# A change to a kernel

A Trainium2 kernel in raw Bass. Each change is traced through the code before it is run; then its result is given, and at the end why.

## The inputs

The reference program's inputs, by name, type and shape:

~~~text
L0_attn_x: float32 [4, 1024, 512]
L0_attn_conv_w: float32 [512, 1, 4]
L0_attn_conv_b: float32 [512]
L0_attn_xproj_w: float32 [160, 512]
L0_attn_dtproj_w: float32 [512, 128]
L0_attn_dtproj_b: float32 [512]
L0_attn_A_log: float32 [512, 16]
L0_attn_D_skip: float32 [512]
L0_ffn_Wg1: float32 [8, 512]
L0_ffn_Wg2: float32 [8, 8]
L0_ffn_Wup: float32 [8, 256, 512]
L0_ffn_bup: float32 [8, 256]
L0_ffn_Wdown: float32 [8, 512, 256]
L0_ffn_bdown: float32 [8, 512]
L0_c: float32 [4, 512]
L0_wmod: float32 [512, 3072]
~~~

## The kernel

This version passes the check below. Parts that the changes do not touch are left out, as marked.

~~~python
import concourse.bass as bass
from concourse import mybir
from contextlib import ExitStack
from collections import Counter
T, D, NS, NC = 4096, 512, 16, 8
CT, FT = 512, 256
NE, NM = 8, 16
NF = 2 * NC
W = 4 * NS
NDA, NDB, NG = 2, 4, 3
NH, NWD = 3, 3
LAG = 6
F0 = 24
EMPTIED = {"rows": ("mod", "mod"), "gbrows": ("gbcp", "gb0"), "tr": ("hm", "hm"),
           "bcp": ("bct", "bct"), "ct": ("ctm", "ctm"), "dtp": ("dtt", "dtt"), "dz": ("m", "m"),
           "ftr": ("fev", "fev"), "r1": ("r12", "tg"), "r2": ("r22", "lg"), "r5": ("r52", "stt"),
           "flip": ("acc", "acc")}
ATTENTION = {
    "ldx": -5, "sta": (7, 9, 11, 13), "nma": 15, "stb": (17, 19, 21, 23), "rsa": 25, "pad": 19, "xn": (27, 29, 29, 31), "tr": (31, 35, 39, 43),
    "hm": (33, 37, 41, 45), "u3": (35, 39, 43, 47), "hc": 47, "ldxp": 47, "lddt": 65, "bcp": 61, "bcq": (63, 67, 69),
    "bct": 71, "bw": 73, "ct": 73, "ctm": 75, "dtp": 71, "dtq": (75, 77, 79), "dtt": 81, "ug": (83, 85, 87, 89),
    "dz": (89, 93, 97, 101), "ab": (91, 95, 99, 103), "m": (91, 95, 99, 103), "ex": (93, 97, 101, 105), "ln": 107,
    "del": (109, 113, 117, 121), "du": (111, 115, 119, 123), "ud": (113, 117, 121, 125)}
TAPS = [(37, 0, 2, None), (41, 0, 1, None), (45, 1, 2, None), (47, 0, 0, 45), (49, 2, 2, None), (51, 1, 1, 49),
        (53, 3, 2, None), (55, 2, 1, 53), (57, 1, 0, None), (59, 3, 1, 57), (61, 2, 0, None), (63, 3, 0, 61)]
ROUTER = {
# ... lines 27 to 35 left out
PAIR = {"sr": -4, "wd": -4, "up": (0, 2), "th": (4, 4), "ys": (4, 4), "t1": (6, 6), "g": (8, 10), "dn": (12, 14),
        "to": (16, 16), "fin": (18, 18), "out": (20, 20), "gbl": 18, "xa": 22}
FAST = {"sr": -4, "wd": -4, "up": (0, 2), "th": (4, 4), "ys": (4, 4), "t1": (4, 4), "g": (6, 8), "dn": (10, 10),
        "to": (16, 16), "fin": (18, 18), "out": (20, 20), "gbl": 18, "xa": 22}
PAIRS = [49 + 8 * p for p in range(16)]
FAST_PAIRS = [49 + 6 * p for p in range(16)]
TAIL_PAIRS = [49 + 8 * p for p in range(16)]
FIRST = ((7, ("gbclamp",)), (17, ("rows", 4)), (19, ("mod", 4)), (21, ("rows", 3)), (23, ("mod", 3)), (25, ("late",)),
         (27, ("bdh",)), (29, ("bdl",)),
         (41, ("xa", 1, 0)), (41, ("xa", 1, 1)), (43, ("xa", 2, 1)), (45, ("gbl", 0)))
SKIP0 = ((2, 6), (3, 8), (0, 14), (1, 18))
SKIP = ((2, 0), (3, 6), (0, 14), (1, 18))
def attention_places(c):
    at = []
    for what, places in ATTENTION.items():
        if what == "ldx" and c < 2:
            continue
        if what == "bcq" or what == "dtq":
            at += [(h, (what, c, kk + 1)) for kk, h in enumerate(places)]
        elif isinstance(places, tuple):
            at += [(h, (what, c, dt)) for dt, h in enumerate(places)]
        else:
            at.append((places, (what, c)))
    for h, dt, tap, scaled in TAPS:
        at += [(h, ("conv", c, dt, tap))] if scaled is None else [(scaled, ("cvs", c, dt, tap)), (h, ("cva", c, dt, tap))]
    return at
def router_places(cs):
    at = []
    for what, places in ROUTER["even" if cs % 2 == 0 else "last" if cs // 2 == NC - 2 else "odd"].items():
        if isinstance(places, tuple):
            at += [(h, (what, cs, i)) for i, h in enumerate(places)]
        else:
            at.append((places, (what, cs)))
    return at
def ffn_places(cs, p):
    c, odd = divmod(cs, 2)
    pair = FAST if c == NC - 2 else PAIR
    b = (FAST_PAIRS if c == NC - 2 else TAIL_PAIRS if c == NC - 1 else PAIRS)[NE * odd + p]
    at = [(b + pair["sr"], ("sr", cs, p)), (b + pair["wd"], ("wd", cs, p))]
    for what in ("up", "th", "ys", "t1", "g"):
        at += [(b + h, (what, cs, 2 * p + i)) for i, h in enumerate(pair[what])]
    for i, h in enumerate(pair["dn"]):
        at += [(b + h, ("dn", cs, 2 * p + i, 0)), (b + h, ("dn", cs, 2 * p + i, 1))]
    if p == NE - 1:
        for what in ("to", "fin", "out"):
            at += [(b + h, (what, cs, j)) for j, h in enumerate(pair[what])]
        if odd and c % 2 and c < NC - 1:
            at.append((b + pair["gbl"], ("gbl", c // 2 + 1)))
        if c + 2 + odd < NC:
            at.append((b + pair["xa"], ("xa", c + 2 + odd, odd)))
    return at
# ... lines 87 to 99 left out
def schedule():
    places = {}
    def place(h, task):
        places.setdefault(h, []).append(task)
    for dt in range(4):
# ... lines 105 to 108 left out
    for h, task in FIRST:
# ... lines 110 to 115 left out
            place(8 * i - 3, ("wu", i))
    for c in range(1, NC):
        for h, task in attention_places(c):
            place(2 * W * (c - 1) + h, task)
    for cs in range(NF):
        for h, task in router_places(cs):
            place(2 * W * (cs // 2 + 1) + h, task)
    for cs in range(NF):
        for p in range(NE):
            for h, task in ffn_places(cs, p):
                place(2 * W * (cs // 2 + 1) + h, task)
    for c in range(0, NC, 2):
        for n in range(NS):
            place(2 * W * c + 8 * n + 11, ("st", c, n))
    turns, sums = {}, {}
    for i in range(W * NC):
        c, n, j = i // W, i // 4 % NS, i % 4
        turns.setdefault(i + LAG, []).append(("flip", c, n, j))
    for c in range(NC):
        for j, h in SKIP if c else SKIP0:
            turns.setdefault(W * c + h // 2, []).append(("flip", c, -1, j))
    for s, flips in turns.items():
        sums[s + 1] = [("acc", *k) for _, *k in flips]
    def unit(i):
        return i // W, i // 4 % NS, i % 4
    order = head()
# ... lines 142 to 155 left out
def adaln_kernel(nc, x, pvec, alog, ct, wmod, xpT, dtT, wg1T, wg2T, wupT, bup, wdT, bdn, out):
    f32, f32r, u32 = mybir.dt.float32, mybir.dt.float32r, mybir.dt.uint32
    ALU, ACT = mybir.AluOpType, mybir.ActivationFunctionType
    EPS = 1e-5
    ctx = ExitStack()
    with ctx:
        def sb(name, shape, dt=f32):
            return ctx.enter_context(nc.sbuf_tensor(name, shape, dt))
        ACC = sb("ACC", [128, 10, D])
        U = sb("U", [128, 4, CT])
        DELP = sb("DELP", [128, 2, 4, CT + 3])
        DEL = DELP[:, :, :, 3:CT + 3]
        DU = sb("DU", [128, 2, 4, CT])
        BR = sb("BR", [128, 2, CT])
        DB = sb("DB", [128, NDB, CT])
        H = sb("H", [128, NH, 4, CT])
        G = sb("G", [128, NG, FT])
        TY = sb("TY", [128, 4 * FT])
        XT = sb("XT", [128, 4 * D])
        XH = XT[:, 0:4 * FT]
        TO = XT[:, 4 * FT:4 * D].rearrange("p (j d) -> p j d", j=2)
        TH = TY[:, 0:2 * FT].rearrange("p (s t) -> p s t", s=2)
        YS = TY[:, 2 * FT:4 * FT].rearrange("p (s t) -> p s t", s=2)
        SR = sb("SR", [128, 2, FT])
        H2H = sb("H2H", [128, 2, 4, FT], f32r)
        H2L = sb("H2L", [128, 2, 4, FT], f32r)
        WUH = sb("WUH", [128, 4, 2048], f32r)
        WUL = sb("WUL", [128, 4, 2048], f32r)
        WD = sb("WD", [128, NWD, 2, D])
        GB = sb("GB", [128, D])
        PV = sb("PV", [128, 4, 7])
        BUP = sb("BUP", [128, NM])
        BUPH = sb("BUPH", [128, NM])
        AN = sb("AN", [128, 4, NS])
        MOD = sb("MOD", [128, 5, 4, 4])
        DGA = sb("DGA", [128, 4, 4])
        WG1 = sb("WG1", [128, 4, NE])
        WG2 = sb("WG2", [NE, NE])
        BDN = sb("BDN", [96, D], f32r)
        ID = sb("ID", [128, 128])
        ONE = sb("ONE", [128, 1])
        MH = sb("MH", [128, 4])
        IO = sb("IO", [128, 104])
        CTM = sb("CTM", [128, 2, 4, NS])
        ST = sb("ST", [128, NS, 4])
        HC = sb("HC", [128, 4, 3])
        ABS, AMV, ARS, ANM = [sb(f"NA{i}", [128, 4, k]) for i, k in enumerate((6, 2, 1, 1))]
        ASM, ANG, ASQ = [sb(f"NB{i}", [128, 4]) for i in range(3)]
        FSM, FNG, FSQ = [sb(f"NG{i}", [128, 2]) for i in range(3)]
        FRS, FNM = [sb(f"NF{i}", [128, 2, 1]) for i in range(2)]
        JUNK = sb("JUNK", [128, 3, D])
        LG = sb("LG", [128, 2, NE])
        MX = sb("MX", [128, 2, NE])
        IX = sb("IX", [128, 2, NE], u32)
        IXF = sb("IXF", [128, 2, NE])
        RS = sb("RS", [128, 4, 2])
        DM, PE1, P1, P2 = [RS[:, i] for i in range(4)]
        S1 = sb("S1", [128, 2, 104])
        S2 = sb("S2", [128, 2, 104])
        SHI = sb("SHI", [128, 2, NE], f32r)
        STT = sb("STT", [104, FT])
        STR = sb("STR", [96, FT], f32r)
        XN2 = XH.rearrange("p (j d) -> p j d", j=2)
        H2F = XH.rearrange("p (j d t) -> p d j t", j=2, d=4)
        HHV, HLV = [[z[:, h].rearrange("p d (j t) -> p d j t", j=2) for h in range(2)] for z in (H2H, H2L)]
        WS = [XH, TY[:]]
        TG, SCT, BDX = STT[0:NE], STT[96:96 + NE], XT[0:96, 4 * FT:4 * FT + D]
        banks = [ctx.enter_context(nc.psum_tensor(f"pb{i}", [128, 512], f32)) for i in range(8)]
        DA, DN = banks[0:2], banks[6:8]
        bscr = nc.dram_tensor("bscr", [NC, NS, CT], f32).ap()
        sscr = nc.dram_tensor("sscr", [2 * NC, NE, FT], f32).ap()
        gscr = nc.dram_tensor("gscr", [4, D], f32).ap()
# ... lines 228 to 231 left out
        CTX = H[:, 1, 3, 0:16].rearrange("p (k b) -> p k b", k=4)
        SC = ST[:, 12:16]
        MT1, MT2 = H[:, 1, 3, 32:48], H[:, 1, 3, 48:64]
        WD0 = WD[:, 0:2].rearrange("p r k d -> p (r k) d")
        WM = [WD0, H[:, 2], XT[:].rearrange("p (k d) -> p k d", k=4), WD0, DEL[:, 1], DU[:, 1]]
# ... lines 237 to 239 left out
        nth, tally = {}, Counter()
        for task in order:
# ... lines 242 to 244 left out
        bank_of, freed = {}, {}
        held, last = {b: None for b in range(2, 8)}, {b: -1 for b in range(2, 8)}
        for task in order:
# ... lines 248 to 253 left out
        S = {}
        for name in ("id0", "id", "one", "mh", "io", "sc0", "sc", "an0", "an", "buph", "modp", "mod",
# ... lines 256 to 264 left out
            S[name] = ctx.enter_context(nc.semaphore(f"s_{name}"))
        def work_bank(eng, task):
            past = freed[task]
            if past is not None:
                sem = next(sem for done, sem in EMPTIED.values() if done == past[0])
                eng.wait_ge(S[sem], nth[past] * (2 if sem in ("fev", "stt") else 1))
            return banks[bank_of[task]]
        def tap_done(eng, c, dt, tap):
            sem = "conv" if ("conv", c, dt, tap) in nth else "cva"
            eng.wait_ge(S[sem], nth[sem, c, dt, tap])
        def up_of(m):
            return banks[5][:, m % 2 * FT:m % 2 * FT + FT]
        def acc_tile(c, j):
            return ACC[:, 2 * (c % 2) + j] if j < 2 else ACC[:, 4 + 2 * (c % 3) + j - 2]
        def shift(g, dt, c):
            return MOD[:, g, dt, c // 2:c // 2 + 1]
        def par(dt, k):
            return PV[:, dt, k:k + 1]
        def xn_of(c):
            return DU[:, c % 2]
        def hm_of(c):
            return DELP[:, c % 2]
        def xp_of(c):
            return xn_of(c)[:, 0:2].rearrange("p k t -> p (k t)")[:, 0:640].rearrange("p (k e) -> p k e", k=4)
        def bct_of(c):
            return xn_of(c)[0:32, 2]
        def dtt_of(c):
            return xn_of(c)[:, 3]
        def slot(c, n, q):
            return (c * NS + n) * 4 + q
        block = ctx.enter_context(nc.Block())
        @block.sync
        def _(eng):
            for task in order:
                what, *k = task
                if what == "begin":
                    eng.dma_start(CTX, ct).then_inc(S["d_ctx"], 16)
                    eng.dma_start(DU[:, 0], x_v[0]).then_inc(S["d_x"], 16)
                    eng.dma_start(PV[:], pvec).then_inc(S["d_pv"], 16)
                    eng.dma_start(WM[1], wm_v[1]).then_inc(S["d_wm1"], 16)
                    eng.dma_start(WM[0], wm_v[0]).then_inc(S["d_wm0"], 16)
                    eng.dma_start(AN[:], alog).then_inc(S["d_alog"], 16)
                    eng.dma_start(WM[2], wm_v[2]).then_inc(S["d_wm2"], 16)
                elif what == "ldb":
# ... lines 309 to 311 left out
                elif what == "ldc":
# ... lines 313 to 319 left out
                    for r in (0, 32, 64):
                        eng.dma_start(BDX[r:r + NE], bdn).then_inc(S["d_bdn"], 16)
                elif what == "ldx":
                    c = k[0]
                    if c == 1:
                        eng.wait_ge(S["gbp"], 1)
                    else:
                        eng.wait_ge(S["dbu"], slot(c - 2, NS - 1, 3) + 1)
                    eng.dma_start(xn_of(c), x_v[c]).then_inc(S["d_x"], 16)
                elif what == "ldxp":
                    eng.wait_ge(S["tr"], nth["tr", k[0], 3])
                    eng.dma_start(xp_of(k[0]), xpT.rearrange("(k p) e -> p k e", p=128)).then_inc(S["d_xp"], 16)
                elif what == "lddt":
# ... lines 333 to 336 left out
                    if c % 2 == 0:
                        eng.wait_ge(S["hc"], c // 2 + 1)
                    eng.dma_start(DEL[:, c % 2, 3], dtT).then_inc(S["d_dtp"], 16)
                elif what == "bw":
                    eng.wait_ge(S["bct"], k[0] + 1)
                    eng.dma_start(bscr[k[0]], bct_of(k[0])[0:16, :]).then_inc(S["d_bw"], 16)
                elif what == "br":
                    c, n = k
                    if n == 0:
                        eng.wait_ge(S["d_bw"], 16 * (c + 1))
                    if c * NS + n >= 2:
                        eng.wait_ge(S["dbu"], slot(c, n - 2, 3) + 1)
                    eng.dma_start(BR[:, n % 2], bscr[c, n:n + 1, :].to_broadcast([128, CT])).then_inc(
                        S[f"d_br{n % 2}"], 16)
                elif what == "xa":
                    c, h = k
                    t = (4 + 2 * (c % 3)) if h else 2 * (c % 2)
                    if (c, h) == (2, 1):
                        eng.wait_ge(S["d_gs"], 16)
                    if c >= 2 + h:
# ... lines 357 to 362 left out
                elif what == "gbl":
# ... lines 364 to 366 left out
                    else:
                        eng.wait_ge(S["to"], 8 * b)
                    eng.dma_start(GB[:], gscr[b:b + 1, :].to_broadcast([128, D])).then_inc(S["d_gb"], 16)
                elif what == "wu":
                    i = k[0]
# ... lines 372 to 409 left out
        def _(eng):
            for task in order:
# ... lines 412 to 474 left out
                elif what == "del" and k[0]:
                    c, dt = k
                    eng.wait_ge(S["m"], nth["m", c, dt])
                    eng.wait_ge(S["ln"], 4 * c + dt + 1)
                    eng.tensor_tensor(DEL[:, c % 2, dt], DEL[:, c % 2, dt], xn_of(c)[:, dt], ALU.add).then_inc(
                        S["del"], 1)
                elif what == "du" and k[0]:
                    c, dt = k
                    eng.wait_ge(S["ug"], nth["ug", c, dt])
                    eng.wait_ge(S["del"], nth["del", c, dt])
                    eng.tensor_tensor(DU[:, c % 2, dt], DEL[:, c % 2, dt], U[:, dt], ALU.mult).then_inc(S["du"], 1)
                elif what == "hl":
                    cs, i = k
# ... lines 488 to 491 left out
                    eng.tensor_tensor(HLV[cs % 2][:, d], H2F[:, d], HHV[cs % 2][:, d].bitcast(f32),
                                      ALU.subtract).then_inc(S["hl"], 1)
                elif what == "wlo":
                    i, half = k
                    kk, h = divmod(i, 2)
                    sl = slice(h * 1024 + half * 512, h * 1024 + half * 512 + 512)
                    eng.wait_ge(S["whi"], i + 1)
                    eng.tensor_tensor(WUL[:, kk, sl], WS[h][:, half * 512:half * 512 + 512], WUH[:, kk, sl].bitcast(f32),
                                      ALU.subtract).then_inc(S["wlo"], 1)
                elif what == "sel1":
                    cs = k[0]
                    if cs == 0:
                        eng.wait_ge(S["io"], 5)
                    else:
                        eng.wait_ge(S["r5"], cs)
                    eng.wait_ge(S["rt"], 9 * cs + 8)
                    for j in range(2):
                        eng.tensor_scalar(S1[:, j], IO[:], IXF[:, j, 0:1], P1[:, j:j + 1], ALU.is_equal,
                                          ALU.mult).then_inc(S["sel"], 1)
                elif what == "sel2":
                    cs = k[0]
                    eng.wait_ge(S["rt"], 9 * cs + 9)
                    for j in range(2):
                        eng.tensor_scalar(S2[:, j], IO[:], IXF[:, j, 1:2], P2[:, j:j + 1], ALU.is_equal,
                                          ALU.mult).then_inc(S["sel"], 1)
                    eng.wait_ge(S["sel"], 7 * cs + 4)
                    eng.tensor_tensor(S1[:], S1[:], S2[:], ALU.add).then_inc(S["sel"], 1)
                    eng.wait_ge(S["sel"], 7 * cs + 5)
                    eng.tensor_copy(SHI[:], S1[:, :, 0:NE]).then_inc(S["sel"], 1)
                    eng.wait_ge(S["sel"], 7 * cs + 6)
                    eng.tensor_tensor(S1[:, :, 32:32 + NE], S1[:, :, 0:NE], SHI[:].bitcast(f32), ALU.subtract).then_inc(
                        S["sel"], 1)
                elif what == "dbu":
                    c, n, q = k
                    i = slot(c, n, q)
                    if n == 0:
                        eng.wait_ge(S["du"], nth["du", c, q])
                    if q == 0:
                        eng.wait_ge(S[f"d_br{n % 2}"], 16 * ((c * NS + n) // 2 + 1))
                    if i >= NDB:
                        eng.wait_ge(S["scan"], i - NDB + 1)
                    eng.tensor_tensor(DB[:, i % NDB], DU[:, c % 2, q], BR[:, n % 2], ALU.mult).then_inc(S["dbu"], 1)
                elif what == "frs":
                    cs = k[0]
                    eng.wait_ge(S["fsq"], 2 * (cs + 1))
                    eng.tensor_scalar(FRS[:, :, 0], FSQ[:], 1.0 / D, EPS, ALU.mult, ALU.add).then_inc(S["frs"], 1)
                    eng.wait_ge(S["frs"], 3 * cs + 1)
                    eng.tensor_tensor(FRS[:, :, 0], FRS[:, :, 0], MH[:, 0:2], ALU.pow).then_inc(S["frs"], 1)
                    eng.wait_ge(S["frs"], 3 * cs + 2)
                    eng.tensor_tensor(FNM[:, :, 0], FNG[:], FRS[:, :, 0], ALU.mult).then_inc(S["frs"], 1)
                elif what == "g":
                    cs, m = k
# ... lines 544 to 546 left out
                    if i >= NG:
                        eng.wait_ge(S["dn1"], i - NG + 1)
                    eng.tensor_tensor(G[:, i % NG], TH[:, m % 2], YS[:, m % 2], ALU.mult).then_inc(S["g"], 1)
                elif what == "fin":
                    cs, j = k
                    acc = acc_tile(cs // 2, 2 * (cs % 2) + j)
                    eng.wait_ge(S["to"], nth["to", cs, j])
                    eng.tensor_tensor(acc, acc, TO[:, j], ALU.add).then_inc(S["fin"], 1)
        @block.scalar
        def _(eng):
            squares = []
            def square_out(eng, sem):
                if len(squares) >= 3:
                    old = squares[-3]
                    eng.wait_ge(S[old], squares[:-2].count(old))
                squares.append(sem)
                return JUNK[:, (len(squares) - 1) % 3]
            for task in order:
                what, *k = task
                if what == "begin":
                    eng.wait_ge(S["d_ctx"], 16)
                    eng.activation(SC, CTX, ACT.Tanh, scale=0.5).then_inc(S["sc0"], 1)
                elif what == "decay":
                    eng.wait_ge(S["d_alog"], 16)
                    eng.activation(AN[:], AN[:], ACT.Exp).then_inc(S["an0"], 1)
                elif what == "gbcp":
                    eng.wait_ge(S["gbp"], 1)
                    eng.activation(GR0, banks[bank_of["gbrows",]][0:4, :], ACT.Copy).then_inc(S["gb0"], 1)
                elif what == "sta" and k[0]:
                    c, j = k
                    if j == 0:
                        eng.wait_ge(S["d_x"], 16 * (c + 1))
                    eng.activation(xn_of(c)[:, j], xn_of(c)[:, j], ACT.Copy, accum_out=ASM[:, j:j + 1]).then_inc(S["asm"], 1)
                elif what == "stb":
                    c, j = k
                    eng.wait_ge(S["ang"], c)
                    eng.activation(square_out(eng, "asq"), xn_of(c)[:, j], ACT.Square, bias=ANG[:, j:j + 1],
                                   accum_out=ASQ[:, j:j + 1]).then_inc(S["asq"], 1)
                elif what == "fst":
                    cs, j = k
                    c, jj = cs // 2, 2 * (cs % 2) + j
                    eng.wait_ge(S["acc"], nth["acc", c, NS - 1, jj])
                    eng.activation(acc_tile(c, jj), acc_tile(c, jj), ACT.Copy, accum_out=FSM[:, j:j + 1]).then_inc(
                        S["fsm"], 1)
                elif what == "fsu":
                    cs, j = k
                    eng.wait_ge(S["fng"], cs + 1)
                    eng.activation(square_out(eng, "fsq"), acc_tile(cs // 2, 2 * (cs % 2) + j), ACT.Square,
# ... lines 595 to 601 left out
                elif what == "hm":
# ... lines 603 to 609 left out
                    eng.activation(hm_of(c)[:, dt, 3:515], banks[bank_of["tr", c, dt]][:], ACT.Identity,
                                   scale=shift(1, dt, c), bias=shift(0, dt, c)).then_inc(S["hm"], 1)
                elif what == "u3":
                    c, dt = k
# ... lines 614 to 652 left out
                elif what == "m" and k[0]:
                    c, dt = k
                    if dt == 0 and c % 2 == 0:
                        eng.wait_ge(S["hc"], c // 2 + 1)
                    eng.activation(DEL[:, c % 2, dt], banks[bank_of["dz", c, dt]][:], ACT.Relu, bias=par(dt, 5)).then_inc(
                        S["m"], 1)
                elif what == "ex":
                    c, dt = k
                    eng.wait_ge(S["ab"], nth["ab", c, dt])
                    eng.activation(xn_of(c)[:, dt], xn_of(c)[:, dt], ACT.Exp, scale=-1.0).then_inc(S["ex"], 1)
                elif what == "ln":
                    c = k[0]
# ... lines 665 to 669 left out
                elif what == "ug":
                    c, dt = k
                    if dt == 0:
                        eng.wait_ge(S["dtp"], c + 1)
                    eng.activation(U[:, dt], U[:, dt], ACT.Copy, scale=shift(2, dt, c)).then_inc(S["ug"], 1)
                elif what == "ud":
                    c, dt = k
                    if c == 0 and dt == 0:
                        eng.wait_ge(S["dga"], 1)
                    eng.wait_ge(S["du"], nth["du", c, dt])
                    eng.activation(U[:, dt], U[:, dt], ACT.Copy, scale=par(dt, 6) if c else DGA[:, dt, 0:1]).then_inc(
                        S["ud"], 1)
                elif what == "da":
                    c, n, q = k
                    i = slot(c, n, q)
                    if i == 0:
                        eng.wait_ge(S["an"], 1)
                    if n == 0:
                        eng.wait_ge(S["del"], nth["del", c, q])
                    if i >= NDA:
                        eng.wait_ge(S["scan"], i - NDA + 1)
                    eng.activation(DA[i % NDA][:], DEL[:, c % 2, q], ACT.Exp, scale=AN[:, q, n:n + 1]).then_inc(
                        S["da"], 1)
                elif what == "st":
                    c, n = k
                    if c == 0 and n == 12:
                        eng.wait_ge(S["modp"], 5)
                    eng.wait_ge(S["scan"], slot(c, n, 3) + 1)
                    eng.activation(ST[:, n], H[:, (c * NS + n) % NH, :, CT - 1], ACT.Copy).then_inc(S["st"], 1)
                elif what == "whi":
                    i = k[0]
                    kk, h = divmod(i, 2)
                    eng.wait_ge(S[f"d_wu{h}"], 16 * (i // 2 + 1))
                    eng.activation(WUH[:, kk, h * 1024:h * 1024 + 1024], WS[h], ACT.Copy).then_inc(S["whi"], 1)
                elif what == "fxn":
                    cs, j = k
# ... lines 706 to 768 left out
        def _(eng):
            def clamp(src, dst, tmp, sem, n0):
                eng.tensor_scalar(tmp, src, 0.0, 2.0, ALU.is_ge, ALU.mult).then_inc(sem, 1)
                eng.wait_ge(sem, n0 + 1)
                eng.tensor_scalar(tmp, tmp, -1.0, None, ALU.add).then_inc(sem, 1)
                eng.wait_ge(sem, n0 + 2)
                eng.tensor_tensor(dst, src, tmp, ALU.mult).then_inc(sem, 1)
                eng.wait_ge(sem, n0 + 3)
                eng.scalar_tensor_tensor(out=dst, in0=dst, scalar=0.25, in1=tmp, op0=ALU.max, op1=ALU.mult).then_inc(
                    sem, 1)
            for task in order:
# ... lines 780 to 823 left out
                elif what == "conv":
# ... lines 825 to 831 left out
                    eng.scalar_tensor_tensor(out=U[:, dt], in0=hm_of(c)[:, dt, tap:tap + 512], scalar=par(dt, tap),
                                             in1=U[:, dt], op0=ALU.mult, op1=ALU.add).then_inc(S["conv"], 1)
                elif what == "m" and k[0] == 0:
                    c, dt = k
# ... lines 836 to 840 left out
                elif what == "del" and k[0] == 0:
                    c, dt = k
                    eng.wait_ge(S["m"], dt + 1)
                    eng.wait_ge(S["ln"], dt + 1)
                    eng.tensor_tensor(DEL[:, 0, dt], DEL[:, 0, dt], xn_of(c)[:, dt], ALU.add).then_inc(S["del"], 1)
                elif what == "du" and k[0] == 0:
                    c, dt = k
                    eng.wait_ge(S["del"], nth["del", c, dt])
                    eng.scalar_tensor_tensor(out=DU[:, c % 2, dt], in0=DEL[:, c % 2, dt], scalar=shift(2, dt, c),
                                             in1=U[:, dt], op0=ALU.mult, op1=ALU.mult).then_inc(S["du"], 1)
                elif what == "scan":
                    c, n, q = k
                    i = slot(c, n, q)
                    if q == 0 and c % 2 and n < NH:
                        eng.wait_ge(S["st"], nth["st", c - 1, NS - NH + n])
                    if q == 0 and c % 2 == 0 and n >= NH:
                        eng.wait_ge(S["st"], nth["st", c, n - NH])
                    if q == 0 and c * NS + n >= NH:
                        pc, pn = divmod(c * NS + n - NH, NS)
                        eng.wait_ge(S["flip"], nth["flip", pc, pn, 3])
                    eng.wait_ge(S["dbu"], i + 1)
                    eng.wait_ge(S["da"], i + 1)
                    eng.tensor_tensor_scan(H[:, (c * NS + n) % NH, q], DA[i % NDA][:], DB[:, i % NDB],
                                           ST[:, n, q:q + 1] if c % 2 else 0.0, ALU.mult, ALU.add).then_inc(
                        S["scan"], 1)
                elif what == "acc":
                    c, n, j = k
                    acc = acc_tile(c, j)
                    if n == 0 and j == 0:
                        eng.wait_ge(S["ctm"], c + 1)
                        eng.wait_ge(S["d_xa0"], 16 * (c + 1))
                    if n < 0 and j == 2:
                        eng.wait_ge(S["d_xa1"], 16 * (c + 1))
                    if nth[task] > 2:
                        eng.wait_ge(S["acc"], nth[task] - 2)
                    eng.wait_ge(S["flip"], nth["flip", c, n, j])
                    eng.scalar_tensor_tensor(out=acc, in0=banks[bank_of["flip", c, n, j]][:],
                                             scalar=1.0 if n < 0 else CTM[:, c % 2, j, n:n + 1], in1=acc, op0=ALU.mult,
                                             op1=ALU.add).then_inc(S["acc"], 1)
                elif what == "r22":
                    cs = k[0]
                    eng.wait_ge(S["g2"], cs + 1)
                    eng.tensor_copy(LG[:].rearrange("p j e -> p (j e)"), banks[bank_of["r2", cs]][:, 0:16]).then_inc(
                        S["lg"], 1)
                elif what == "r3":
                    cs = k[0]
                    eng.wait_ge(S["lg"], cs + 1)
                    for j in range(2):
                        eng.max(MX[:, j], LG[:, j]).then_inc(S["rt"], 1)
                elif what == "r31":
                    cs = k[0]
                    eng.wait_ge(S["rt"], 9 * cs + 2)
                    eng.tensor_tensor(DM, MX[:, :, 1], MX[:, :, 0], ALU.subtract).then_inc(S["rt"], 1)
                    for j in range(2):
                        eng.max_index(IX[:, j], MX[:, j], LG[:, j]).then_inc(S["rt"], 1)
                elif what == "r4":
                    cs = k[0]
                    eng.wait_ge(S["rt"], 9 * cs + 5)
                    eng.tensor_copy(IXF[:], IX[:]).then_inc(S["rt"], 1)
                elif what == "r40":
                    cs = k[0]
                    eng.wait_ge(S["e1"], cs + 1)
                    eng.tensor_scalar(P1, PE1, 1.0, None, ALU.add).then_inc(S["rt"], 1)
                elif what == "r41":
                    eng.wait_ge(S["rt"], 9 * k[0] + 7)
                    eng.reciprocal(P1, P1).then_inc(S["rt"], 1)
                elif what == "r42":
                    cs = k[0]
                    eng.wait_ge(S["rt"], 9 * cs + 8)
                    eng.tensor_tensor(P2, PE1, P1, ALU.mult).then_inc(S["rt"], 1)
                elif what == "ys":
                    cs, m = k
                    i = cs * NM + m
                    if m % 2 == 0:
                        eng.wait_ge(S[f"d_sr{m // 2 % 2}"], 16 * (i // 4 + 1))
                    eng.wait_ge(S["th"], i // 2 * 2 + 2)
                    eng.scalar_tensor_tensor(out=YS[:, m % 2], in0=up_of(m),
                                             scalar=BUP[:, m:m + 1], in1=SR[:, m // 2 % 2], op0=ALU.add,
                                             op1=ALU.mult).then_inc(S["ys"], 1)
                elif what == "to":
                    cs, j = k
# ... lines 922 to 926 left out
                    eng.wait_ge(S[f"dn{j}"], NM * (cs + 1))
                    eng.tensor_tensor(TO[:, j], DN[j][:], GB[:], ALU.mult).then_inc(S["to"], 1)
        @block.tensor
        def _(eng):
            for task in order:
# ... lines 932 to 989 left out
                        eng.wait_ge(S["d_dtp"], 16 * (c + 1))
                        eng.wait_ge(S["dtt"], c + 1)
                    b = work_bank(eng, task)
                    eng.matmul(b[:], DEL[:, c % 2, 3][:, dt * 128:dt * 128 + 128], dtt_of(c), start=True,
                               stop=True).then_inc(S["dz"], 1)
                elif what == "flip":
                    c, n, j = k
                    if n < 0 and j == 2:
                        eng.wait_ge(S["ud"], 4 * (c + 1))
                    if n >= 0 and j == 0:
                        eng.wait_ge(S["scan"], slot(c, n, 3) + 1)
                    b = work_bank(eng, task)
                    src = U if n < 0 else H[:, (c * NS + n) % NH]
                    for dt in range(4):
                        t = eng.transpose(b[:, dt * 128:dt * 128 + 128], src[:, dt, j * 128:j * 128 + 128], ID[:])
                    t.then_inc(S["flip"], 1)
                elif what == "ftr":
                    cs, h = k
                    b = work_bank(eng, task)
                    for d in range(2):
                        for j in range(2):
# ... lines 1011 to 1074 left out
def kernel(L0_attn_x, L0_attn_conv_w, L0_attn_conv_b, L0_attn_xproj_w, L0_attn_dtproj_w, L0_attn_dtproj_b,
# ... lines 1076 to 1080 left out
    def col(a):
        return np.asarray(a).reshape(4, 128, -1).transpose(1, 0, 2)
# ... lines 1083 to 1101 left out
    for name, a in ins.items():
        a = np.ascontiguousarray(a)
        arrays[f"in_{name}"] = a
        args.append(nc.dram_tensor(f"in_{name}", a.shape, mybir.dt.from_np(a.dtype), kind="ExternalInput").ap())
    args.append(nc.dram_tensor("out_0", (T, D), mybir.dt.float32, kind="ExternalOutput").ap())
# ... lines 1107 to 1110 left out
~~~

## The check

Each version is built for the chip and then run in the instruction-level simulator with its race detector on. The run must end, and the outputs must be finite and agree with the reference within bounds. A version can fail by a data race, a semaphore race, a deadlock, NaN or inf, wrong values, a read of memory that it has not written, or a refusal by the build. The simulator fills memory that was never written with NaN and refuses most reads of bytes that still belong to an earlier tile. The race detector takes semaphore waits and drains, with what follows from them, as order. Queue order serves between TensorE's matmuls and transposes, except in the row-tile case below; on another engine it does not order a compute instruction's write after an earlier compute instruction's read, whatever the distance. It also counts as data races, when nothing orders them, two engines on one PSUM bank and 32-partition quadrant, reads included; two matmuls from different row tiles of one tiling mode into one bank and quadrant; and two Pool instructions in which different Q7 cores both read or both write the same 16 partitions, the cores being counted from each operand's start partition. A wait on an engine's compute instruction covers its earlier compute instructions. Most reads of SBUF or PSUM bytes last written under another tensor's name are refused, padding included.

## Change 1, to the kernel above

~~~diff
--- before.py
+++ after.py
@@ -9,6 +9,7 @@
 W = 4 * NS
 NDA, NDB, NG = 2, 4, 3
 NH, NWD = 3, 3
+SPLIT = {NC - 1}
 LAG = 6
 F0 = 24
 EMPTIED = {"rows": ("mod", "mod"), "gbrows": ("gbcp", "gb0"), "tr": ("hm", "hm"),
@@ -45,6 +46,15 @@
          (41, ("xa", 1, 0)), (41, ("xa", 1, 1)), (43, ("xa", 2, 1)), (45, ("gbl", 0)))
 SKIP0 = ((2, 6), (3, 8), (0, 14), (1, 18))
 SKIP = ((2, 0), (3, 6), (0, 14), (1, 18))
+def part(c, g, r):
+    if c in SPLIT:
+        h, k = divmod(g, NS // 2)
+        return 2 * k + r // 2, h, (2 * (r % 2), 2 * (r % 2) + 1), 2 * k + r // 2, 2 * h + r % 2
+    return g, None, (r,), g, r
+def state_from(c, h):
+    return c % 2 == 1 or h == 1
+def state_kept(c, g):
+    return c % 2 == 0 or (c in SPLIT and g < NS // 2)
 def attention_places(c):
     at = []
     for what, places in ATTENTION.items():
@@ -119,14 +129,15 @@
             place(2 * W * (c - 1) + h, task)
     for cs in range(NF):
         for h, task in router_places(cs):
-            place(2 * W * (cs // 2 + 1) + h, task)
+            place(2 * W * (cs // 2 + 1) - (W if cs % 2 == 0 and cs // 2 in SPLIT else 0) + h, task)
     for cs in range(NF):
         for p in range(NE):
             for h, task in ffn_places(cs, p):
                 place(2 * W * (cs // 2 + 1) + h, task)
-    for c in range(0, NC, 2):
-        for n in range(NS):
-            place(2 * W * c + 8 * n + 11, ("st", c, n))
+    for c in range(NC):
+        for g in range(NS):
+            if state_kept(c, g):
+                place(2 * W * c + 8 * g + 11, ("st", c, g))
     turns, sums = {}, {}
     for i in range(W * NC):
         c, n, j = i // W, i // 4 % NS, i % 4
@@ -292,7 +303,34 @@
             return xn_of(c)[:, 3]
         def slot(c, n, q):
             return (c * NS + n) * 4 + q
+        def last_sum(c, j):
+            return (NS // 2 * (j // 2 + 1) - 1, 2 + j % 2) if c in SPLIT else (NS - 1, j)
+        def rows_of_b(c, g):
+            return sum(32 if cc in SPLIT else 16 for cc in range(c + 1) for gg in range(g % 2, NS, 2)
+                       if (cc, gg) <= (c, g))
         block = ctx.enter_context(nc.Block())
+        def select(eng, what, cs):
+            if what == "sel1":
+                if cs == 0:
+                    eng.wait_ge(S["io"], 5)
+                else:
+                    eng.wait_ge(S["r5"], cs)
+                eng.wait_ge(S["rt"], 9 * cs + 8)
+                for j in range(2):
+                    eng.tensor_scalar(S1[:, j], IO[:], IXF[:, j, 0:1], P1[:, j:j + 1], ALU.is_equal,
+                                      ALU.mult).then_inc(S["sel"], 1)
+            else:
+                eng.wait_ge(S["rt"], 9 * cs + 9)
+                for j in range(2):
+                    eng.tensor_scalar(S2[:, j], IO[:], IXF[:, j, 1:2], P2[:, j:j + 1], ALU.is_equal,
+                                      ALU.mult).then_inc(S["sel"], 1)
+                eng.wait_ge(S["sel"], 7 * cs + 4)
+                eng.tensor_tensor(S1[:], S1[:], S2[:], ALU.add).then_inc(S["sel"], 1)
+                eng.wait_ge(S["sel"], 7 * cs + 5)
+                eng.tensor_copy(SHI[:], S1[:, :, 0:NE]).then_inc(S["sel"], 1)
+                eng.wait_ge(S["sel"], 7 * cs + 6)
+                eng.tensor_tensor(S1[:, :, 32:32 + NE], S1[:, :, 0:NE], SHI[:].bitcast(f32), ALU.subtract).then_inc(
+                    S["sel"], 1)
         @block.sync
         def _(eng):
             for task in order:
@@ -346,8 +384,15 @@
                         eng.wait_ge(S["d_bw"], 16 * (c + 1))
                     if c * NS + n >= 2:
                         eng.wait_ge(S["dbu"], slot(c, n - 2, 3) + 1)
-                    eng.dma_start(BR[:, n % 2], bscr[c, n:n + 1, :].to_broadcast([128, CT])).then_inc(
-                        S[f"d_br{n % 2}"], 16)
+                    if c in SPLIT:
+                        for r in (0, 2):
+                            st, h, _, _, _ = part(c, n, r)
+                            eng.dma_start(BR[:, n % 2, r // 2 * FT:r // 2 * FT + FT],
+                                          bscr[c, st:st + 1, h * FT:h * FT + FT].to_broadcast([128, FT])).then_inc(
+                                S[f"d_br{n % 2}"], 16)
+                    else:
+                        eng.dma_start(BR[:, n % 2], bscr[c, n:n + 1, :].to_broadcast([128, CT])).then_inc(
+                            S[f"d_br{n % 2}"], 16)
                 elif what == "xa":
                     c, h = k
                     t = (4 + 2 * (c % 3)) if h else 2 * (c % 2)
@@ -498,39 +543,25 @@
                     eng.wait_ge(S["whi"], i + 1)
                     eng.tensor_tensor(WUL[:, kk, sl], WS[h][:, half * 512:half * 512 + 512], WUH[:, kk, sl].bitcast(f32),
                                       ALU.subtract).then_inc(S["wlo"], 1)
-                elif what == "sel1":
-                    cs = k[0]
-                    if cs == 0:
-                        eng.wait_ge(S["io"], 5)
-                    else:
-                        eng.wait_ge(S["r5"], cs)
-                    eng.wait_ge(S["rt"], 9 * cs + 8)
-                    for j in range(2):
-                        eng.tensor_scalar(S1[:, j], IO[:], IXF[:, j, 0:1], P1[:, j:j + 1], ALU.is_equal,
-                                          ALU.mult).then_inc(S["sel"], 1)
-                elif what == "sel2":
-                    cs = k[0]
-                    eng.wait_ge(S["rt"], 9 * cs + 9)
-                    for j in range(2):
-                        eng.tensor_scalar(S2[:, j], IO[:], IXF[:, j, 1:2], P2[:, j:j + 1], ALU.is_equal,
-                                          ALU.mult).then_inc(S["sel"], 1)
-                    eng.wait_ge(S["sel"], 7 * cs + 4)
-                    eng.tensor_tensor(S1[:], S1[:], S2[:], ALU.add).then_inc(S["sel"], 1)
-                    eng.wait_ge(S["sel"], 7 * cs + 5)
-                    eng.tensor_copy(SHI[:], S1[:, :, 0:NE]).then_inc(S["sel"], 1)
-                    eng.wait_ge(S["sel"], 7 * cs + 6)
-                    eng.tensor_tensor(S1[:, :, 32:32 + NE], S1[:, :, 0:NE], SHI[:].bitcast(f32), ALU.subtract).then_inc(
-                        S["sel"], 1)
+                elif what in ("sel1", "sel2") and k[0] < NF - 2:
+                    select(eng, what, k[0])
                 elif what == "dbu":
-                    c, n, q = k
-                    i = slot(c, n, q)
+                    c, n, r = k
+                    i = slot(c, n, r)
+                    _, h, qs, _, _ = part(c, n, r)
                     if n == 0:
-                        eng.wait_ge(S["du"], nth["du", c, q])
-                    if q == 0:
-                        eng.wait_ge(S[f"d_br{n % 2}"], 16 * ((c * NS + n) // 2 + 1))
+                        eng.wait_ge(S["du"], nth["du", c, qs[-1]])
+                    if r == 0:
+                        eng.wait_ge(S[f"d_br{n % 2}"], rows_of_b(c, n))
                     if i >= NDB:
                         eng.wait_ge(S["scan"], i - NDB + 1)
-                    eng.tensor_tensor(DB[:, i % NDB], DU[:, c % 2, q], BR[:, n % 2], ALU.mult).then_inc(S["dbu"], 1)
+                    if h is None:
+                        eng.tensor_tensor(DB[:, i % NDB], DU[:, c % 2, r], BR[:, n % 2], ALU.mult).then_inc(S["dbu"], 1)
+                    else:
+                        b = BR[:, n % 2, r // 2 * FT:r // 2 * FT + FT]
+                        eng.tensor_tensor(DB[:, i % NDB].rearrange("p (k t) -> p k t", k=2),
+                                          DU[:, c % 2, qs[0]:qs[0] + 2, h * FT:h * FT + FT],
+                                          b.unsqueeze(1).to_broadcast([128, 2, FT]), ALU.mult).then_inc(S["dbu"], 1)
                 elif what == "frs":
                     cs = k[0]
                     eng.wait_ge(S["fsq"], 2 * (cs + 1))
@@ -585,7 +616,7 @@
                 elif what == "fst":
                     cs, j = k
                     c, jj = cs // 2, 2 * (cs % 2) + j
-                    eng.wait_ge(S["acc"], nth["acc", c, NS - 1, jj])
+                    eng.wait_ge(S["acc"], nth[("acc", c, *last_sum(c, jj))])
                     eng.activation(acc_tile(c, jj), acc_tile(c, jj), ACT.Copy, accum_out=FSM[:, j:j + 1]).then_inc(
                         S["fsm"], 1)
                 elif what == "fsu":
@@ -680,22 +711,34 @@
                     eng.activation(U[:, dt], U[:, dt], ACT.Copy, scale=par(dt, 6) if c else DGA[:, dt, 0:1]).then_inc(
                         S["ud"], 1)
                 elif what == "da":
-                    c, n, q = k
-                    i = slot(c, n, q)
+                    c, n, r = k
+                    i = slot(c, n, r)
+                    st, h, qs, _, _ = part(c, n, r)
                     if i == 0:
                         eng.wait_ge(S["an"], 1)
                     if n == 0:
-                        eng.wait_ge(S["del"], nth["del", c, q])
+                        eng.wait_ge(S["del"], nth["del", c, qs[-1]])
                     if i >= NDA:
                         eng.wait_ge(S["scan"], i - NDA + 1)
-                    eng.activation(DA[i % NDA][:], DEL[:, c % 2, q], ACT.Exp, scale=AN[:, q, n:n + 1]).then_inc(
-                        S["da"], 1)
+                    if h is None:
+                        eng.activation(DA[i % NDA][:], DEL[:, c % 2, r], ACT.Exp, scale=AN[:, r, n:n + 1]).then_inc(
+                            S["da"], 1)
+                    else:
+                        eng.activation(DA[i % NDA][:, 0:FT], DEL[:, c % 2, qs[0], h * FT:h * FT + FT], ACT.Exp,
+                                       scale=AN[:, qs[0], st:st + 1])
+                        eng.activation(DA[i % NDA][:, FT:CT], DEL[:, c % 2, qs[1], h * FT:h * FT + FT], ACT.Exp,
+                                       scale=AN[:, qs[1], st:st + 1]).then_inc(S["da"], 1)
                 elif what == "st":
                     c, n = k
                     if c == 0 and n == 12:
                         eng.wait_ge(S["modp"], 5)
                     eng.wait_ge(S["scan"], slot(c, n, 3) + 1)
-                    eng.activation(ST[:, n], H[:, (c * NS + n) % NH, :, CT - 1], ACT.Copy).then_inc(S["st"], 1)
+                    if c in SPLIT:
+                        eng.activation(ST[:, 2 * n:2 * n + 2].rearrange("p n q -> p q n"),
+                                       H[:, (c * NS + n) % NH].rearrange("p q (n t) -> p q n t", n=2)[:, :, :, FT - 1],
+                                       ACT.Copy).then_inc(S["st"], 1)
+                    else:
+                        eng.activation(ST[:, n], H[:, (c * NS + n) % NH, :, CT - 1], ACT.Copy).then_inc(S["st"], 1)
                 elif what == "whi":
                     i = k[0]
                     kk, h = divmod(i, 2)
@@ -849,33 +892,44 @@
                     eng.scalar_tensor_tensor(out=DU[:, c % 2, dt], in0=DEL[:, c % 2, dt], scalar=shift(2, dt, c),
                                              in1=U[:, dt], op0=ALU.mult, op1=ALU.mult).then_inc(S["du"], 1)
                 elif what == "scan":
-                    c, n, q = k
-                    i = slot(c, n, q)
-                    if q == 0 and c % 2 and n < NH:
-                        eng.wait_ge(S["st"], nth["st", c - 1, NS - NH + n])
-                    if q == 0 and c % 2 == 0 and n >= NH:
-                        eng.wait_ge(S["st"], nth["st", c, n - NH])
-                    if q == 0 and c * NS + n >= NH:
+                    c, n, r = k
+                    i = slot(c, n, r)
+                    st, h, qs, _, _ = part(c, n, r)
+                    if r == 0 and c * NS + n >= NH:
                         pc, pn = divmod(c * NS + n - NH, NS)
                         eng.wait_ge(S["flip"], nth["flip", pc, pn, 3])
+                        if state_kept(pc, pn):
+                            eng.wait_ge(S["st"], nth["st", pc, pn])
+                    if r == 0 and h == 1:
+                        eng.wait_ge(S["st"], nth["st", c, n - NS // 2])
                     eng.wait_ge(S["dbu"], i + 1)
                     eng.wait_ge(S["da"], i + 1)
-                    eng.tensor_tensor_scan(H[:, (c * NS + n) % NH, q], DA[i % NDA][:], DB[:, i % NDB],
-                                           ST[:, n, q:q + 1] if c % 2 else 0.0, ALU.mult, ALU.add).then_inc(
-                        S["scan"], 1)
+                    if h is None:
+                        eng.tensor_tensor_scan(H[:, (c * NS + n) % NH, r], DA[i % NDA][:], DB[:, i % NDB],
+                                               ST[:, n, r:r + 1] if state_from(c, h) else 0.0, ALU.mult,
+                                               ALU.add).then_inc(S["scan"], 1)
+                    else:
+                        for x, q in enumerate(qs):
+                            t = eng.tensor_tensor_scan(H[:, (c * NS + n) % NH, q, r // 2 * FT:r // 2 * FT + FT],
+                                                       DA[i % NDA][:, x * FT:x * FT + FT],
+                                                       DB[:, i % NDB, x * FT:x * FT + FT],
+                                                       ST[:, st, q:q + 1] if state_from(c, h) else 0.0, ALU.mult,
+                                                       ALU.add)
+                        t.then_inc(S["scan"], 1)
                 elif what == "acc":
-                    c, n, j = k
+                    c, n, r = k
+                    _, _, _, st, j = part(c, n, r) if n >= 0 else (0, 0, 0, 0, r)
                     acc = acc_tile(c, j)
-                    if n == 0 and j == 0:
+                    if n == 0 and r == 0:
                         eng.wait_ge(S["ctm"], c + 1)
                         eng.wait_ge(S["d_xa0"], 16 * (c + 1))
                     if n < 0 and j == 2:
                         eng.wait_ge(S["d_xa1"], 16 * (c + 1))
                     if nth[task] > 2:
                         eng.wait_ge(S["acc"], nth[task] - 2)
-                    eng.wait_ge(S["flip"], nth["flip", c, n, j])
-                    eng.scalar_tensor_tensor(out=acc, in0=banks[bank_of["flip", c, n, j]][:],
-                                             scalar=1.0 if n < 0 else CTM[:, c % 2, j, n:n + 1], in1=acc, op0=ALU.mult,
+                    eng.wait_ge(S["flip"], nth["flip", c, n, r])
+                    eng.scalar_tensor_tensor(out=acc, in0=banks[bank_of["flip", c, n, r]][:],
+                                             scalar=1.0 if n < 0 else CTM[:, c % 2, j, st:st + 1], in1=acc, op0=ALU.mult,
                                              op1=ALU.add).then_inc(S["acc"], 1)
                 elif what == "r22":
                     cs = k[0]
@@ -908,6 +962,8 @@
                     cs = k[0]
                     eng.wait_ge(S["rt"], 9 * cs + 8)
                     eng.tensor_tensor(P2, PE1, P1, ALU.mult).then_inc(S["rt"], 1)
+                elif what in ("sel1", "sel2") and k[0] >= NF - 2:
+                    select(eng, what, k[0])
                 elif what == "ys":
                     cs, m = k
                     i = cs * NM + m
@@ -993,15 +1049,15 @@
                     eng.matmul(b[:], DEL[:, c % 2, 3][:, dt * 128:dt * 128 + 128], dtt_of(c), start=True,
                                stop=True).then_inc(S["dz"], 1)
                 elif what == "flip":
-                    c, n, j = k
-                    if n < 0 and j == 2:
+                    c, n, r = k
+                    if n < 0 and r == 2:
                         eng.wait_ge(S["ud"], 4 * (c + 1))
-                    if n >= 0 and j == 0:
+                    if n >= 0 and r == 0:
                         eng.wait_ge(S["scan"], slot(c, n, 3) + 1)
                     b = work_bank(eng, task)
                     src = U if n < 0 else H[:, (c * NS + n) % NH]
                     for dt in range(4):
-                        t = eng.transpose(b[:, dt * 128:dt * 128 + 128], src[:, dt, j * 128:j * 128 + 128], ID[:])
+                        t = eng.transpose(b[:, dt * 128:dt * 128 + 128], src[:, dt, r * 128:r * 128 + 128], ID[:])
                     t.then_inc(S["flip"], 1)
                 elif what == "ftr":
                     cs, h = k
~~~

### Trace

1. The hunks, in order.
 - `SPLIT = {7}` and the helpers `part`, `state_from`, `state_kept`.
 - `schedule`: the router of cs 14 moves 64 half-steps earlier; `st` tasks are added for (7, 0..7).
 - `last_sum`, `rows_of_b`, and `select` as a helper.
 - Sync `br`: two half-row DMAs into BR for chunk 7, on `d_br0/1`.
 - `sel1`/`sel2`: cs >= 14 leaves the engine that ran them for the one that runs the scans; S1, S2, SHI, semaphore `sel`.
 - `dbu`, `da`, `st`, `scan`, `acc`, `flip`: new indexing of DB, DA, H, ST, ACC and CTM.
 - `fst`: waits on another `acc` count.

2. Mapping of `part(7,g,r)`. For g=0: r=0 gives state 0, qs (0,1); r=1 state 0, qs (2,3); r=2 state 1, qs (0,1); r=3 state 1, qs (2,3). For g=7 the states are 14 and 15; g=8 has h=1 and state 0 again; g=15, r=3 gives state 15, h=1. The scan writes `H[..., q, r // 2 * FT : +FT]`, so each H slot holds state 2k in columns 0-255 and 2k+1 in 256-511, all four q filled. Flip r takes columns r*128, which is state 2k+r//2 and token tile 2h+r%2, matching the fourth and fifth values. The values are consistent.

3. B rows. `rows_of_b(c,g)` for c<7 counts 16 per earlier group of the same parity: c=0, g=3 gives 32, equal to the old 16*(3//2+1). For c=7, g=0 it is 16*56+32=928, and the two DMAs add exactly 32. BR reuse still waits for `dbu` of group n-2. The broadcast operand is [128,2,256] against a [128,2,256] DU slice; shapes agree.

4. `da` and `scan` pairs. Only the second of two instructions increments. Both DA halves are written by one engine, and a wait on an instruction covers its earlier ones, so the scan's `da` wait covers both; the same holds for the two scans. The n==0 waits use `qs[-1]`, so r=0 waits for `du`/`del` of dt 1 and r=1 for dt 3. Those counts cover the lower dt as well.

5. States. Is ST read before it is saved? Scan (7,0) waits for st(6,13) and reads states 0 and 1; (7,2) waits for st(6,15); (7,3) waits for st(7,0), later in the same count. So h=0 has all of chunk 6's states. st(7,k) waits for scan (7,k,3), which covers the reads of ST[2k:2k+2], and writes those two rows from columns 255 and 511. Scan (7,8+k) waits `nth["st", c, n - NS // 2]`, that is st(7,k). The removed waits for odd c, n<3 and for even c, n>=3 are the cases where `state_kept(pc, pn)` is true. ST is ordered.

6. Moved selection. sel1(14) waits for `r5` >= 14 and `rt` >= 134, so cs 13's use of S1 is over, its `sel` increments having fed it. The internal waits 7cs+4, +5, +6 travel with the helper. Whether H2H, XH and the banks are free for cs 14 at 960+h depends on ROUTER and on waits in omitted lines; that is left undecided.

7. `fst`. Tile 0 ends at (7,7,2), tile 1 at (7,7,3), tiles 2 and 3 at (7,15,2) and (7,15,3). `last_sum(7,0)` is (7,2) and `last_sum(7,3)` is (15,3). Correct.

8. Accumulation order. The guard is `if nth[task] > 2: eng.wait_ge(S["acc"], nth[task] - 2)`: it waits for the sum two places back and says nothing of the sum just before. Is the same ACC tile ever used by neighbours? In an ordinary group the tiles run 0,1,2,3, four apart. In chunk 7 they run 0,1,0,1 (h=0), exactly two apart, which the guard covers.

9. The skip sums interrupt this. For c=7 the SKIP turns relative to 448 are j=2 at 0, j=3 at 3, j=0 at 7, j=1 at 9. The group flips are at i+6: (0,0) at 6, (0,1) at 7, (0,2) at 8, (0,3) at 9. The main loop appends before the skips, and `sums[s + 1]` keeps that order. The sums are therefore: (0,0) tile 0; (0,1) tile 1; (-1,0) tile 0; (0,2) tile 0; (0,3) tile 1; (-1,1) tile 1; (1,0) tile 0.

10. Two adjacent pairs share a tile. (0,2) follows (-1,0), both on ACC tile 0 of chunk 7; (-1,1) follows (0,3), both on tile 1, and these two stand in the same list `sums[448 + 10]`. Before the change (0,2) and (0,3) went to tiles 2 and 3, and no neighbours shared a tile.

11. Does another wait close it? acc(7,-1,1) waits for `acc` >= its number minus 2, which is (0,2), and for flip (7,-1,1). That flip belongs to turn 9, listed ahead of the sums of turn 10. Its `work_bank` wait can name only a task that had freed the bank by then, not acc(0,3). `d_xa1` applies only to j == 2 with n<0, and `ctm`/`d_xa0` only to n=0, r=0. Nothing orders the pair. Each is an in-place read and write of `acc`, so the second reads what the first writes and writes what it reads. The Trainium skill's Vector page says that the pipeline DRAIN does not make a same-engine read-after-write safe, and the check does not take queue order for a write after an earlier read at any distance.

12. Weighing. State hand-over, B rows and the H layout trace clean. The lost distance in `acc` is met at group 0 of chunk 7 on every schedule that keeps the sums in list order. The detector should report the unordered accesses to ACC. The forecast is a data race.

Verdict before the run: it fails with a data race (chance of passing: 6 in 100).

### Result

The version failed with a data race.

~~~text
RaceCondition: Single-core race (core 0)
READ(ACC) without proper synchronization with prior op WRITE(ACC) which is DVE instruction #1373, but this READ is only synchronized with DVE instructions through #1372.
Prior Instruction I-12086 : DVE TensorScalarPtr wait:S[s_flip]>=481 out=[dt.float32@ACC_set+1024:[[5120, 128], [1, 512]]] in=[dt.float32@pb3_set:[[512, 128], [1, 512]], 1, dt.float32@ACC_set+1024:[[5120, 128], [1, 512]]] op0=AluOpType.mult reverse0=False op1=AluOpType.add reverse1=False apply_transpose=False is_tensor_scalar_addr=False is_scalar_tensor_tensor=True is_tensor_tensor_scan=False negate_second_output=False  update:S[s_acc]++1
Current Instruction I-12093 : DVE TensorScalarPtr wait:S[s_flip]>=482 out=[dt.float32@ACC_set+1024:[[5120, 128], [1, 512]]] in=[dt.float32@pb2_set:[[512, 128], [1, 512]], dt.float32@CTM_set+65:[[128, 128], [1, 1]], dt.float32@ACC_set+1024:[[5120, 128], [1, 512]]] op0=AluOpType.mult reverse0=False op1=AluOpType.add reverse1=False apply_transpose=False is_tensor_scalar_addr=False is_scalar_tensor_tensor=True is_tensor_tensor_scan=False negate_second_output=False  update:S[s_acc]++1
~~~

## Trying a fix

Steps 8 to 10 found it. The prior write, `flip` 481 with scalar 1, is acc(7,-1,0); the current read, `flip` 482 with `CTM_set+65`, is acc(7,0,2). Both use tile 2 (`ACC_set+1024`, chunk-local tile 0). The two-back wait reaches only #1372, not #1373.

~~~diff
--- before.py
+++ after.py
@@ -926,6 +926,7 @@
                     if n < 0 and j == 2:
                         eng.wait_ge(S["d_xa1"], 16 * (c + 1))
-                    if nth[task] > 2:
-                        eng.wait_ge(S["acc"], nth[task] - 2)
+                    gap = 1 if c in SPLIT else 2
+                    if nth[task] > gap:
+                        eng.wait_ge(S["acc"], nth[task] - gap)
                     eng.wait_ge(S["flip"], nth["flip", c, n, r])
                     eng.scalar_tensor_tensor(out=acc, in0=banks[bank_of["flip", c, n, r]][:],
~~~

Each sum of chunk 7 now waits for the sum just before it, which closes the tile 0 pair and the later (0,3), (-1,1) pair on tile 1. The awaited sum is earlier in the same engine's order, so the wait adds no cycle, and no count changes. Other chunks keep four distinct tiles. The remaining risk is the earlier router of cs 14, whose omitted waits on H2H, XH and banks the run had not yet reached. Chance of passing: 73 in 100.

The patched version passed the check.

The run confirms that ordering the neighbouring sums of chunk 7 was all the check still asked for; the patched version was not run on a chip. It cures the fault and keeps the change whole, but `gap = 1` orders more than needed: only two neighbouring pairs in that chunk share a tile. What it gives up is the two-back allowance for chunk 7's other neighbours, on different tiles. The moved router, a named risk, passed too.

## Why change 1 failed

The check wants order, by a semaphore wait or a drain, between two in-place sums on one tile. A wait two places back supplies it only while such sums stand at least two apart. The change moved (0,2) and (0,3) of chunk 7 to tiles 0 and 1, next to the skip sums on those tiles.

The stale cases on the Trainium skill's Vector page are a scalar operand and a tile's tail, not two equal 512-wide streams, so whether a chip would give wrong sums here is unclear; none was tried.

The trace in hindsight. The forecast was right. Steps 8, 9 and 10 decided it and hold. Step 6 was left undecided because of omitted lines, and the bank remark in step 11 rests on omitted allocation code. The patched version keeps the moved router and `select`, so the simulator accepts those. The failing run reported only the pair on tile 0. The pair on tile 1 follows from the printed order, but no run shows it reported.

To carry over. When a change remaps which accumulator tile each step updates, list the in-place sums in issue order, including those scheduled by a separate table, and check that updates of one tile stay at least as far apart as the fixed-distance semaphore wait reaches, or are ordered in some other way.
